# A change to a kernel

A Trainium2 kernel in raw Bass. Each change is traced through the code before it is run; then its result is given, and at the end why.

## The inputs

The reference program's inputs, by name, type and shape:

~~~text
L0_attn_x: float32 [4, 512, 256]
L0_attn_wq: float32 [256, 256]
L0_attn_bq: float32 [256]
L0_attn_wk: float32 [256, 256]
L0_attn_bk: float32 [256]
L0_attn_wv: float32 [256, 256]
L0_attn_bv: float32 [256]
L0_attn_wg: float32 [256, 256]
L0_attn_bg: float32 [256]
L0_attn_wo: float32 [256, 256]
L0_attn_bo: float32 [256]
L0_attn_gn_w: float32 [256]
L0_attn_gn_b: float32 [256]
L0_attn_gamma: float32 [16]
L0_ffn_gate_kernel: float32 [256, 8]
L0_ffn_w0_kernel: float32 [8, 256, 512]
L0_ffn_w1_kernel: float32 [8, 256, 512]
L0_ffn_wo_kernel: float32 [8, 512, 256]
L0_c: float32 [4, 256]
L0_wmod: float32 [256, 1536]
~~~

## The kernel

This version passes the check below. Parts that the changes do not touch are left out, as marked.

~~~python
from contextlib import ExitStack
import concourse.bass as bass
from concourse import mybir
F32 = mybir.dt.float32
F32R = mybir.dt.float32r
I32 = mybir.dt.int32
U32 = mybir.dt.uint32
ALU = mybir.AluOpType
ACT = mybir.ActivationFunctionType
AX = mybir.AxisListType
P = 128
B, S, D = 4, 512, 256
H, DH = 16, 16
FT = D // P
HPT = H // FT
NC = S // P
NTOK = B * S
E, F = 8, 512
KF = F // P
TOPK = 2
EPS = 1e-5
COMB, TOK, GB, ROW = D, D + E, D + E + 1, D + E + 1 + D
META = ROW - D
REGION = NTOK + P
PAD_ROW = E * REGION
N_TILES = (NTOK * TOPK + E * (P - 1)) // P
EARLY = 9
assert EARLY <= -(-((B - 2) * S * TOPK - E * (P - 1)) // P)
WE = FT * F * 2 + KF * D
CH = 64
NCH = S // CH
PAIRS = 4
SETS = 2
def front_items():
    per_batch = [("hT0", "act"), ("hT1", "act"), ("q0", "act"), ("q1", "act"), ("k0", "act"), ("k1", "act"),
                 ("v01", "dve"), ("kd01", "dve"), ("kd23", "dve"), ("v23", "dve"), ("g0", "act"), ("g1", "act")]
    per_batch += [(f"s{u}{j}", "dve") for u in range(SETS) for j in range(PAIRS)]
    g1 = ("g1", "act")
    last = [x for x in per_batch if x != g1] + [g1]
    return [(b, n, w) for b in range(B) for n, w in (last if b == B - 1 else per_batch)]
# ... lines 41 to 50 stand in the diff
            items += [(b, "stE", "dve"), (b, "stO", "dve")]
        if b == B - 1:
            items += [(b, "firsts", "dve"), (b, "fold", "dve")]
        if b >= 1:
            items += [(b - 1, "h2T0", "act"), (b - 1, "h2T1", "act"), (b - 1, "logits", "dve")]
    return items + [(B - 1, "rank", "dve")]
LATER = ("h2T0", "h2T1", "logits", "rank")
class Ring:
    def __init__(self, items, banks, full, drained):
        self.place = {(b, n): i for i, (b, n, _) in enumerate(items)}
        self.who = [w for _, _, w in items]
        self.banks, self.full, self.drained = banks, full, drained
    def bank(self, b, name):
        return self.banks[self.place[b, name] % len(self.banks)]
    def filled(self, b, name):
        return self.place[b, name] + 1
    def drain_of(self, i):
        w = self.who[i]
        return self.drained[w], self.who[:i + 1].count(w)
    def drains(self, b, name):
        return self.drain_of(self.place[b, name])
    def free(self, b, name, back=None):
        i = self.place[b, name] - (back or len(self.banks))
        return self.drain_of(i) if i >= 0 else None
def adaln_block(nc, x, wq, bq, wk, bk, wv, bv, wg, bg, wo, bo, gn_w, gn_b, gamma,
                gate_k, w0, w1, wo_e, c, wmod, out):
    ctx = ExitStack()
    with ctx:
        offset = {}
        def sb(name, shape, dt=F32):
            offset[name] = nc.sbuf_base
            return ctx.enter_context(nc.sbuf_tensor(name, shape, dt))
        def sem(name):
            return ctx.enter_context(nc.semaphore(name))
        ctx.enter_context(nc.allow_non_contiguous_dma(reason="small vectors"))
        routed = nc.dram_tensor("routed", [PAD_ROW + P, ROW], F32, kind="Internal").ap()
        gb_dram = nc.dram_tensor("gb_dram", [B, D], F32, kind="Internal").ap()
        gsc_dram = nc.dram_tensor("gsc_dram", [B, 3 * D], F32, kind="Internal").ap()
        xs = sb("xs", [P, B * NC, D])
        wq_s, wk_s, wv_s, wg_s, wo_s = (sb(n, [P, FT, D]) for n in ("wq_s", "wk_s", "wv_s", "wg_s", "wo_s"))
        gate_s = sb("gate_s", [P, FT, E])
        we = sb("we", [P, E, WE])
        wmod_s = we[:, E - 1, :].rearrange("p (k n) -> p k n", k=FT)
        bq_s, bk_s, bg_s, bgh_s, gnw_s, gnb_s, gcol = (
            sb(n, [P, FT]) for n in ("bq_s", "bk_s", "bg_s", "bgh_s", "gnw_s", "gnb_s", "gcol"))
        bv_bc, bo_bc = sb("bv_bc", [P, D]), sb("bo_bc", [P, D])
        gam_bc = sb("gam_bc", [P, H])
        ident, tri, ones, blkavg = (sb(n, [P, P]) for n in ("ident", "tri", "ones", "blkavg"))
        hmask = sb("hmask", [P, HPT])
        par, bqp, blk32 = sb("par", [P, 2]), sb("bqp", [P, 2, FT]), sb("blk32", [P, 2 * DH])
        erow_i, erow = sb("erow_i", [P, E], I32), sb("erow", [P, E])
        ebase_i, ebase = sb("ebase_i", [P, E], I32), sb("ebase", [P, E])
        tokid = sb("tokid", [P, B * NC], I32)
        modT = sb("modT", [P, 4, FT, B])
        saT, ca1T, sbT, cb1T = (modT[:, u, :, :] for u in range(4))
        ga_bc, sbcb = sb("ga_bc", [P, 2, D]), sb("sbcb", [P, 2 * D])
        dmask = sb("dmask", [P, PAIRS, FT, 2, CH])
        qdec = sb("qdec", [P, FT, CH + 1])
        kdec = sb("kdec", [P, H])
        gch = sb("gch", [P, FT, 2 * DH, NCH - 1])
        mhalf = sb("mhalf", [P, NC])
        mv1 = sb("mv1", [P, B * NC, 2])
        ve1, nm1, rs1, nmr1 = (sb(n, [P, B * NC]) for n in ("ve1", "nm1", "rs1", "nmr1"))
        xn = sb("xn", [P, NC, D])
        hT = sb("hT", [P, FT, S])
        parts = sb("parts", [P, FT, S])
        stm, state = (parts[:, u, 0:FT * 2 * DH * (NCH - 1)]
                      .rearrange("p (f d c) -> p f d c", f=FT, c=NCH - 1) for u in range(2))
        qT = parts
        kT, qd = sb("kT", [P, FT, S]), sb("qd", [P, FT, S])
        qeo = sb("qeo", [P, FT, NCH, 2, CH])
# ... lines 122 to 124 left out
        sm = sb("sm", [P, SETS, PAIRS, 2, FT, 2, CH])
# ... lines 126 to 128 left out
        gst, gmv, gav, gd, gd2, gve, grs, gA, gt, gB = (
            sb("gst", [P, FT, 2, 6]), sb("gmv", [P, FT, 2]), sb("gav", [P, FT, 2]), sb("gd", [P, FT]),
            sb("gd2", [P, FT]), sb("gve", [P, FT]), sb("grs", [P, FT]), sb("gA", [P, FT]),
            sb("gt", [P, FT]), sb("gB", [P, FT]))
# ... lines 133 to 175 left out
        meta.append(wv_s[:, :, :].rearrange("p k n -> p (k n)")[:, FT * D - META:])
# ... lines 177 to 180 left out
        front = Ring(front_items(), ps[2:6], sem("front_full"), {"act": sem("front_act"), "dve": sem("front_dve")})
        tail = Ring(tail_items(), ps[6:8], sem("tail_full"), {"act": sem("tail_act"), "dve": sem("tail_dve")})
# ... lines 183 to 195 left out
        ve1_ready, rstd1, shift1, ve2_ready, rstd2, grstd = sems("ve1_ready rstd1 shift1 ve2_ready rstd2 grstd")
# ... lines 197 to 199 left out
        gn_stat, gn_full, gn_dev, gn_ab, ro_ready, prod_ready = sems(
            "gn_stat gn_full gn_dev gn_ab ro_ready prod_ready")
# ... lines 202 to 205 left out
        pad_ready, pad_early, pad_out, tls_ready, table_pe, tab_ready = sems(
            "pad_ready pad_early pad_out tls_ready table_pe tab_ready")
# ... lines 208 to 219 left out
        def run_steps(eng, step, first=0):
# ... lines 221 to 223 left out
            eng.wait_ge(tab_ready, 4)
# ... lines 225 to 253 left out
        def wait(eng, pair):
            if pair is not None:
                eng.wait_ge(pair[0], pair[1])
# ... lines 257 to 264 left out
        def _(sp):
# ... lines 266 to 292 left out
            def store_x(b, done_sem):
                wait(sp, tail.drains(b, "wo23"))
# ... lines 295 to 321 left out
            sp.wait_ge(tab_ready, 2)
# ... lines 323 to 339 left out
            sp.wait_ge(tab_ready, 4)
# ... lines 341 to 354 left out
        def _(pool):
# ... lines 356 to 393 left out
            def group_power(b):
                wait(pool, tail.drains(b, "gn"))
# ... lines 396 to 409 left out
                                ALU.mult).then_inc(h2m_ready, 1)
                pool.wait_ge(h2m_ready, b + 1)
                g.tensor_tensor(hv, hv, sbcb[:, 0:D].unsqueeze(1).broadcast_to([P, NC, D]),
                                ALU.add).then_inc(h2_ready, 1)
            def scale_wo(b):
                if b:
                    pool.wait_ge(tail.full, tail.filled(b - 1, "wo23"))
                pool.wait_ge(ga_in[b % 2], 16 * (b // 2 + 1))
                g.tensor_tensor(wob[:, :, :], wo_s[:, :, :], ga_bc[:, b % 2:b % 2 + 1, :].broadcast_to([P, FT, D]),
                                ALU.mult).then_inc(wob_ready, 1)
            def add_bias(b):
                bog = ga_bc[:, b % 2:b % 2 + 1, :]
                pool.wait_ge(wob_ready, b + 1)
                g.tensor_tensor(bog, bog, bo_bc[:, :].unsqueeze(1), ALU.mult).then_inc(bog_ready, 1)
                xb = xs[:, NC * b:NC * b + NC, :]
                pool.wait_ge(xn_ready, NC * b + NC)
                pool.wait_ge(bog_ready, b + 1)
                g.tensor_tensor(xb, xb, bog.broadcast_to([P, NC, D]), ALU.add).then_inc(x1_ready, 1)
            def scatter(b, tiles):
                if 0 in tiles:
                    settle(pool, [(idx_ready, b + 1), (row_ready, b + 1), (gb_rows, 16 * NC * (b + 1)),
                                  (h2_ready, b + 1)], pool_passed)
                for t in tiles:
                    for k in range(TOPK):
                        g.indirect_dma_start(routed, bass.IndirectOffsetOnAxis(ap=idx[:, k, t:t + 1], axis=0),
                                             h2[:, t, :], None).then_inc(scattered, 16)
            pool.sem_inc(added_ok, 4)
            pool.wait_ge(const_ready, CONSTS)
            first_scale(0)
            for b in range(B):
                p = b - 1
                if p >= 0:
                    group_power(p)
                decay_q(b, 0)
                decay_q(b, 1)
                if p >= 1:
                    scatter(p - 1, range(NC))
                if p >= 0:
                    second_scale(p)
                if b == 0:
                    for later in range(1, B):
                        first_scale(later)
                    pool.wait_ge(wo_in, 16 * 2)
                scale_wo(b)
                add_bias(b)
                if p >= 0:
                    modulate(p)
            group_power(B - 1)
            scatter(B - 2, range(NC))
            second_scale(B - 1)
            def weights_lo(i, s):
                e = pool.value_load(table(i)[0:1, 1, bass.ds(i, 1)], min_val=0, max_val=E - 1)
                pool.wait_ge(w_hi_ready[1], i + (1 - EARLY))
                g.tensor_tensor(w_lo[1], expert_up(e, 1), w_hi[1].bitcast(F32), ALU.subtract)\
                    .then_inc(w_lo_ready[1], 1)
            def add_rows(i, s, first=False):
                if not first:
                    pool.wait_ge(added, 16 * i)
                    pool.sem_inc(added_ok, 1)
                settle(pool, [(y_done, i + 3)], pool_passed)
                g.indirect_dma_start(out, bass.IndirectOffsetOnAxis(
                    ap=meta[s % 4][:, TOK - D:TOK - D + 1].bitcast(I32), axis=0), ey[s % 2], None,
                    compute_op=ALU.add).then_inc(added, 16)
                if not (isinstance(i, int) and not EARLY <= i + 3 < N_TILES):
                    weights_lo(i + 3, s + 3)
            pool.wait_ge(x2_out, 16 * (B - 1))
            pool.wait_ge(prod_ready, FT * B)
            g.memset(tmpl, 0.0).then_inc(tmpl_zero, 1)
            pool.wait_ge(tmpl_zero, 1)
            g.iota(tmpl[:, TOK:TOK + 1].bitcast(I32), [[0, 1]], base=NTOK, channel_multiplier=1).then_inc(tmpl_ready, 1)
            for i in range(EARLY):
# ... lines 481 to 488 stand in the diff
            loops = (N_TILES - 3 - EARLY) // 4
            with pool.Fori(0, loops) as j:
                for s in range(EARLY, EARLY + 4):
                    add_rows(4 * j + s, s)
            for i in range(EARLY + 4 * loops, N_TILES):
                add_rows(i, i)
        @block.scalar
        def _(act):
            a = nc.scalar
            act.wait_ge(c_in, 16)
            a.activation(c_t, c_s, ACT.Tanh, scale=0.5).then_inc(tanh_c, 1)
            act.dma_start(bq_s[:, :], col(bq)).then_inc(bq_in, 16)
            for s, v in ((bk_s, bk), (bg_s, bg), (gnw_s, gn_w), (gnb_s, gn_b)):
                act.dma_start(s[:, :], col(v)).then_inc(small_in, 16)
            act.dma_start(bv_bc[:, :], bv.partition_broadcast(P)).then_inc(small_in, 16)
            act.dma_start(bo_bc[:, :], bo.partition_broadcast(P)).then_inc(small_in, 16)
            act.dma_start(gam_bc[:, :], gamma.partition_broadcast(P)).then_inc(small_in, 16)
            for ft in range(FT):
                act.dma_start(gcol[:, ft:ft + 1], gamma[ft * HPT:(ft + 1) * HPT].unsqueeze(1).unsqueeze(2)
                              .broadcast_to([HPT, DH, 1])).then_inc(small_in, 16)
            def normed(b):
                act.wait_ge(shift1, b + 1)
                if b:
                    act.wait_ge(tail.full, tail.filled(b - 1, "stO"))
                for t in range(NC):
                    i = NC * b + t
                    a.activation(xn[:, t, :], tile_of_x(i), ACT.Identity, scale=rs1[:, i:i + 1],
                                 bias=nmr1[:, i:i + 1]).then_inc(xn_ready, 1)
            def features(b):
                for ft in range(FT):
                    act.wait_ge(front.full, front.filled(b, f"hT{ft}"))
                    a.activation(hT[:, ft, :], front.bank(b, f"hT{ft}")[:, :], ACT.Identity,
                                 scale=ca1T[:, ft, b:b + 1], bias=saT[:, ft, b:b + 1])\
                        .then_inc(front.drained["act"], 1)
            def queries(b):
                for ft in range(FT):
                    act.wait_ge(front.full, front.filled(b, f"q{ft}"))
                    src = front.bank(b, f"q{ft}")[:, :]
                    a.activation(qT[:, ft, :], src, ACT.Identity, bias=bq_s[:, ft:ft + 1]).then_inc(qt_ready, 1)
                    for q in range(2):
                        last = a.activation(qeo[:, ft, :, q, :], src.rearrange("p (c n) -> p c n", c=NCH),
                                            ACT.Identity, scale=par[:, q:q + 1], bias=bqp[:, q, ft:ft + 1])
                    last.then_inc(front.drained["act"], 1)
            def keys(b, ft):
                act.wait_ge(front.full, front.filled(b, f"k{ft}"))
                a.activation(kT[:, ft, :], front.bank(b, f"k{ft}")[:, :], ACT.Identity,
                             bias=bk_s[:, ft:ft + 1]).then_inc(front.drained["act"], 1)
            def gate(b, ft):
                act.wait_ge(front.full, front.filled(b, f"g{ft}"))
                a.activation(z[:, ft, :], front.bank(b, f"g{ft}")[:, :], ACT.Identity,
                             bias=bg_s[:, ft:ft + 1]).then_inc(z_ready, 1)
                a.activation(th[:, ft, :], front.bank(b, f"g{ft}")[:, :], ACT.Tanh, scale=0.5,
                             bias=bgh_s[:, ft:ft + 1]).then_inc(z_ready, 1)
                act.wait_ge(z_ready, 2 * (FT * b + ft + 1))
                act.sem_inc(front.drained["act"], 1)
            def group_normed(b):
                act.wait_ge(gn_ab, b + 1)
                for ft in range(FT):
                    for r in range(2):
                        a.activation(ro[:, ft, :].rearrange("p (t r n) -> p t r n", r=2, n=CH)[:, :, r, :],
                                     ret_of(r, ft), ACT.Identity, scale=gA[:, ft:ft + 1],
                                     bias=gB[:, ft:ft + 1]).then_inc(ro_ready, 1)
            def h2_features(b, tiles=range(FT)):
                for ft in tiles:
                    act.wait_ge(tail.full, tail.filled(b, f"h2T{ft}"))
                    a.activation(h2T[b][:, ft, :], tail_bank(b, f"h2T{ft}")[:, :], ACT.Identity,
                                 scale=cb1T[:, ft, b:b + 1], bias=sbT[:, ft, b:b + 1]).then_inc(tail.drained["act"], 1)
            def second_normed(b):
                act.wait_ge(shift2, b + 1)
                if b:
                    act.wait_ge(scattered, SCATTERS * b)
# ... lines 560 to 605 left out
            def weights_hi(i, s, which):
                if isinstance(i, int) and i == EARLY:
                    act.wait_ge(tab_ready, 4)
# ... lines 609 to 613 left out
            def act_step(i, s, between=None):
                if not (isinstance(i, int) and not 0 <= i - 1 < N_TILES):
                    turn_back(i - 1, s - 1)
                if between is not None:
                    between()
# ... lines 619 to 629 left out
            act_step(3, 3, between=lambda: h2_features(b, [1]))
# ... lines 631 to 633 left out
        def _(dve):
# ... lines 635 to 641 left out
                def wait(self):
                    dve.wait_ge(self.s, self.k)
# ... lines 644 to 747 left out
            def states(b):
# ... lines 749 to 761 left out
                wait(dve, tail.drains(b, "stO"))
# ... lines 763 to 769 left out
            def masks(b, u):
                if u:
                    dve.wait_ge(z_done, FT * b + (1 if b == B - 1 else FT))
                for j in range(PAIRS):
# ... lines 774 to 788 left out
            def group_center(b):
                dve.wait_ge(gn_full, b + 1)
                gb_ = tail.bank(b, "gn")
# ... lines 792 to 794 left out
            def group_variance(b):
                dve.wait_ge(tail.full, tail.filled(b, "gn"))
                v.scalar_tensor_tensor(out=gve[:, :], in0=tail.bank(b, "gn")[:, 8:8 + FT], scalar=EPS,
                                       in1=gav[:, :, 1], op0=ALU.add, op1=ALU.add).then_inc(tail.drained["dve"], 1)
            def group_scale(b):
                dve.wait_ge(grstd, b + 1)
                tl.link(v.scalar_tensor_tensor(out=gA[:, :], in0=grs[:, :], scalar=0.5, in1=gnw_s[:, :],
                                               op0=ALU.mult, op1=ALU.mult))
                tl.link(v.tensor_tensor(gt[:, :], gav[:, :, 0], gA[:, :], ALU.mult))
                v.tensor_tensor(gB[:, :], gnb_s[:, :], gt[:, :], ALU.subtract).then_inc(gn_ab, 1)
            def gated(b):
                dve.wait_ge(z_done, FT * b + FT)
                for ft in range(FT):
                    dve.wait_ge(ro_ready, 2 * FT * b + 2 * ft + 2)
# ... lines 809 to 811 left out
            def attention_out(b):
                dve.wait_ge(x1_ready, b + 1)
                for n, t0 in (("wo01", 0), ("wo23", 2)):
# ... lines 815 to 818 left out
                    wait(dve, tail.drains(b, n))
# ... lines 820 to 826 left out
            def choose_top(b):
                wait(dve, tail.drains(b, "logits"))
# ... lines 829 to 855 left out
            def places(b):
                dve.wait_ge(tail.full, tail.filled(b, "rank"))
                rk = tail_bank(b, "rank")
# ... lines 859 to 863 left out
            def rows_of_tokens(b):
                wait(dve, tail.drains(b, "rank"))
# ... lines 866 to 887 left out
            def tiles_before(rnd):
                table_full(rnd, 1, "counts")
                ins = v.tensor_scalar(cnti[:, :], table_ps(rnd, "counts")[0:E, 0:1], float(P - 1) * rnd, None, ALU.add)
                if rnd:
                    tb.link(ins)
                else:
                    ins.then_inc(tail.drained["dve"], 1)
                    wait(dve, tail.drains(B - 1, "counts"))
# ... lines 896 to 898 left out
            def tile_columns(rnd):
# ... lines 900 to 904 left out
                else:
                    ins.then_inc(tail.drained["dve"], 1)
                    wait(dve, tail.drains(B - 1, "firsts"))
# ... lines 908 to 922 left out
            def table_rows(rnd):
# ... lines 924 to 928 left out
                v.tensor_scalar(tabi[rnd][:, 0, lo:hi], src[0:1, 128 + lo:128 + hi], float(PAD_ROW), None,
                                ALU.add).then_inc(tab_ready, 1)
                ins = v.tensor_copy(tabi[rnd][:, 1, lo:hi], src[0:1, 128 + N_TILES + lo:128 + N_TILES + hi])
                if rnd:
                    ins.then_inc(tab_ready, 1)
                else:
                    ins.then_inc(tail.drained["dve"], 1)
                    wait(dve, tail.drains(B - 1, "fold"))
                    dve.sem_inc(tab_ready, 1)
                dve.wait_ge(tab_ready, 2 * rnd + 2)
            for b in range(B):
                p, last = b - 1, b == B - 1
                if p >= 0:
# ... lines 942 to 950 left out
                    group_scale(p)
# ... lines 952 to 954 left out
                    attention_out(p)
                if last:
                    tiles_before(0)
                rows_k(b)
                rows_v(b, "v23", 2)
                fr.wait()
                if b == 0:
                    first_stats(1)
                states(b)
                if last:
                    tile_columns(0)
                if b == 0:
                    first_stats(2)
                gates(b, 0)
                masks(b, 0)
                if last:
                    table_rows(0)
                else:
                    gates(b, 1)
                if b == 0:
                    first_stats(3)
                masks(b, 1)
                if p >= 0:
                    take_logits(p)
                    choose_top(p)
                    choose_places(p)
                    choose_weights(p)
            def take_rows(i, s):
                dve.wait_ge(rt_full, i + 1)
                turned = ps[4][:, 0:D].rearrange("p (k n) -> p k n", k=FT)
                if early(i):
                    v.tensor_copy(rT[s % 2], turned).then_inc(rt_dve, 1)
                else:
                    v.tensor_copy(rT_hi[s % 2], turned).then_inc(rt_hi, 1)
                    dve.wait_ge(rt_hi, i + (1 - EARLY))
                    v.tensor_tensor(rT_lo[s % 2], turned, rT_hi[s % 2].bitcast(F32), ALU.subtract).then_inc(rt_dve, 1)
                dve.wait_ge(added_ok, i + 1)
                v.tensor_copy(meta[s % 4][:, :].bitcast(I32), rows[s % 2][:, D:ROW].bitcast(I32)).then_inc(row_used, 1)
            def silu_mul(i, s):
                dve.wait_ge(th_done, i + 1)
                v.scalar_tensor_tensor(out=eth[s % 2], in0=eth[s % 2], scalar=1.0, in1=up_ps[s % 2][0][:, :],
                                       op0=ALU.add, op1=ALU.mult).then_inc(in_done, 1)
            def hidden(i, s):
                dve.wait_ge(up1_full, i + 1)
                dve.wait_ge(in_done, 2 * i + 5)
                dve.wait_ge(it_full, i + 1)
                v.tensor_tensor(ein[s % 2], eth[s % 2], up_ps[s % 2][1][:, :], ALU.mult).then_inc(in_done, 1)
            def weighted(i, s):
                e = dve.value_load(table(i)[0:1, 1, bass.ds(i, 1)], min_val=0, max_val=E - 1)
                dve.wait_ge(dn_full, i + 3)
                dve.wait_ge(added_ok, i + 3)
                v.scalar_tensor_tensor(out=ey[s % 2], in0=down_ps,
                                       scalar=meta[s % 4][:, bass.ds(e, 1)], in1=meta[s % 4][:, GB - D:META],
                                       op0=ALU.mult, op1=ALU.mult).then_inc(y_done, 1)
            def weights_lo(i, s):
                e = dve.value_load(table(i)[0:1, 1, bass.ds(i, 1)], min_val=0, max_val=E - 1)
                dve.wait_ge(w_hi_ready[0], i + (1 - EARLY))
                v.tensor_tensor(w_lo[0], expert_up(e, 0), w_hi[0].bitcast(F32), ALU.subtract)\
                    .then_inc(w_lo_ready[0], 1)
            def dve_step(i, s, hidden_made=False):
                const = isinstance(i, int)
                if not hidden_made and not (const and not 0 <= i - 1 < N_TILES):
                    hidden(i - 1, s - 1)
                if not (const and not 0 <= i - 2 < N_TILES):
                    weighted(i - 2, s - 2)
                if not (const and not 0 <= i + 1 < N_TILES):
                    take_rows(i + 1, s + 1)
                if not (const and not 0 <= i < N_TILES):
                    silu_mul(i, s)
                if not (const and not EARLY <= i + 1 < N_TILES):
                    weights_lo(i + 1, s + 1)
            b = B - 1
# ... lines 1027 to 1046 stand in the diff
                dve_step(i, i, hidden_made=i == 2)
                if i == 3:
                    take_logits(b)
                    choose_top(b)
                    choose_places(b)
                    choose_weights(b)
                elif i == 4:
                    places(b)
                    rows_of_tokens(b)
                    tiles_of_experts(1)
                elif i == 5:
                    tiles_before(1)
                elif i == 6:
                    tile_columns(1)
                elif i == 7:
                    table_rows(1)
            run_steps(dve, dve_step, first=8)
        @block.tensor
        def _(pe):
            mm, tr = nc.tensor.matmul, nc.tensor.transpose
            pe.wait_ge(silu_ready, 1)
            pe.wait_ge(const_ready, CONSTS)
            for k in range(FT):
                last = tr(ps[4][:, k * B:(k + 1) * B], c_t[:, k * P:(k + 1) * P], ident[0:B, 0:B])
            last.then_inc(setup_pe, 1)
            pe.wait_ge(silu_ready, 2)
            pe.wait_ge(wmod_in, 16)
            def mod_columns(u, at):
                for m in range(FT):
                    for k in range(FT):
                        last = mm(ps[5][:, (u * FT + m) * B:(u * FT + m + 1) * B],
                                  wmod_s[:, k, at * D + m * P:at * D + (m + 1) * P], siluT[:, k, 0:B],
                                  start=k == 0, stop=k == FT - 1)
                return last
            mod_columns(0, 0)
            mod_columns(1, 1).then_inc(setup_pe, 1)
            pe.wait_ge(modT_ready, 2)
            def turn_x(b):
                for ft in range(FT):
                    n = f"hT{ft}"
                    if ft == 0:
                        pe.wait_ge(xn_ready, NC * b + NC)
                    wait(pe, front.free(b, n))
                    for t in range(NC):
                        last = tr(front.bank(b, n)[:, t * P:(t + 1) * P], xn[:, t, ft * P:(ft + 1) * P], ident[:, :])
                    last.then_inc(front.full, 1)
            def project(b, w, s, ft):
                n = f"{w}{ft}"
                wait(pe, front.free(b, n))
                for k in range(FT):
                    last = mm(front.bank(b, n)[:, :], s[:, k, ft * P:(ft + 1) * P], hT[:, k, :],
                              start=k == 0, stop=k == FT - 1)
                last.then_inc(front.full, 1)
            def rows_k(b):
                wait(pe, front.drains(b, "k1"))
                for n, c0 in (("kd01", 0), ("kd23", 2)):
                    wait(pe, front.free(b, n))
                    for c in range(2):
                        for ft in range(FT):
                            last = tr(front.bank(b, n)[:, c * D + ft * P:c * D + (ft + 1) * P],
                                      kT[:, ft, (c0 + c) * P:(c0 + c + 1) * P], ident[:, :])
                    last.then_inc(front.full, 1)
            def rows_v(b, n, t0):
                wait(pe, front.free(b, n))
                for t in range(2):
                    for k in range(FT):
                        last = mm(front.bank(b, n)[:, t * D:(t + 1) * D], hT[:, k, (t0 + t) * P:(t0 + t + 1) * P],
                                  wv_s[:, k, :], start=k == 0, stop=k == FT - 1)
                last.then_inc(front.full, 1)
            def state_parts(b):
                wait(pe, front.drains(b, "kd23"))
                wait(pe, front.drains(b, "v23"))
                for n in ("stE", "stO"):
                    wait(pe, tail_free(b, n))
                for t in range(NC):
                    for ft in range(FT):
                        for r in range(2 if t < NC - 1 else 1):
                            for j in range(PAIRS):
# ... lines 1125 to 1146 left out
            def from_states(b):
                pe.wait_ge(qd_ready, FT * b + FT)
                pe.wait_ge(state_ready, b + 1)
                pe.wait_ge(ro_ready, 2 * FT * b)
                for c in range(1, NCH):
                    r, t = c % 2, c // 2
                    for ft in range(FT):
                        for j in range(PAIRS):
# ... lines 1155 to 1158 left out
            def values(b, u):
                wait(pe, front.drains(b, f"s{u}{PAIRS - 1}"))
                for t in range(2):
                    for i in range(FT):
                        for q in range(2):
                            for r in range(2):
# ... lines 1165 to 1167 left out
                                for j in range(PAIRS):
# ... lines 1169 to 1174 left out
            def average(b):
                pe.wait_ge(gn_stat, b + 1)
                wait(pe, tail_free(b, "gn"))
                mm(tail.bank(b, "gn")[:, 0:2 * FT], blkavg[:, :], gmv[:, :, :].rearrange("p k m -> p (k m)"),
                   start=True, stop=True).then_inc(gn_full, 1)
            def average_dev(b):
                pe.wait_ge(gn_dev, b + 1)
                mm(tail.bank(b, "gn")[:, 8:8 + FT], blkavg[:, :], gd2[:, :], start=True, stop=True)\
                    .then_inc(tail.full, 1)
            def out_rows(b):
                pe.wait_ge(wob_ready, b + 1)
                pe.wait_ge(prod_ready, FT * b + FT)
                for n, t0 in (("wo01", 0), ("wo23", 2)):
                    wait(pe, tail_free(b, n))
                    for t in range(2):
                        for k in range(FT):
                            last = mm(tail.bank(b, n)[:, t * D:(t + 1) * D], ro[:, k, (t0 + t) * P:(t0 + t + 1) * P],
                                      wob[:, k, :], start=k == 0, stop=k == FT - 1)
                    last.then_inc(tail.full, 1)
# ... lines 1194 to 1201 left out
            def router(b):
                wait(pe, tail_free(b, "logits"))
                wait(pe, tail.drains(b, "h2T1"))
# ... lines 1205 to 1209 left out
            def rank(b):
                wait(pe, tail_free(b, "rank"))
                pe.wait_ge(msk_ready, b + 1)
                mv = msk[:, :, :].rearrange("p t e -> p (t e)")
                mm(tail_bank(b, "rank")[:, 0:NC * E], tri[:, :], mv, start=True, stop=True)
                mm(tail_bank(b, "rank")[:, 64:64 + NC * E], ones[:, :], mv, start=True, stop=True).then_inc(tail.full, 1)
            def counts(rnd):
                if rnd:
                    pe.wait_ge(pad_ready, 1)
                    dst, full = table_ps(1, "counts"), table_pe
                else:
                    pe.wait_ge(pad_early, 1)
                    wait(pe, tail_free(B - 1, "counts"))
                    dst, full = table_ps(0, "counts"), tail.full
                rows_so_far = carry[:, 0, :] if rnd else carry_early[:, :]
                mm(dst[0:E, 0:1], rows_so_far, ident[:, 0:1], start=True, stop=True).then_inc(full, 1)
# ... lines 1226 to 1228 left out
                    dst, full = table_ps(1, "firsts"), table_pe
                else:
                    wait(pe, tail_free(B - 1, "firsts"))
                    dst, full = table_ps(0, "firsts"), tail.full
                mm(dst[0:E, 1:2], tri[0:E, 0:E], tls[:, :], start=True, stop=True).then_inc(full, 1)
            def fold(rnd):
                pe.wait_ge(tls_ready, 2 * rnd + 2)
                if rnd:
                    dst, full = table_ps(1, "fold"), table_pe
                else:
                    wait(pe, tail_free(B - 1, "fold"))
                    dst, full = table_ps(0, "fold"), tail.full
                mm(dst[0:1, 128:128 + 2 * N_TILES], ones[0:E, 0:1], tab[:, :, :].rearrange("e a n -> e (a n)"),
                   start=True, stop=True).then_inc(full, 1)
            def turn_rows(i, s):
                pe.wait_ge(row_in[s % 2], 16 * row_loads(i, s))
                if not (isinstance(i, int) and i < 1):
                    pe.wait_ge(rt_dve, i)
                for k in range(FT):
                    last = tr(ps[4][:, k * P:(k + 1) * P], rows[s % 2][:, k * P:(k + 1) * P], ident[:, :])
                last.then_inc(rt_full, 1)
            turn_x(0)
            for k in range(FT):
                for m in range(4):
                    last = mm(ps[6][32 * m:32 * m + 32, 0:D], siluT[:, k, :],
                              wmod_s[:, k, 2 * D + m * D:2 * D + (m + 1) * D],
                              start=k == 0, stop=k == FT - 1, skip_group_check=True)
            mod_columns(2, 3)
            mod_columns(3, 4).then_inc(setup_pe, 1)
            pe.wait_ge(w_in, 16 * 4)
            for b in range(B):
                p, final = b - 1, b == B - 1
                wait(pe, front.drains(b, "hT1"))
                project(b, "q", wq_s, 0)
                if b == 0:
                    pe.wait_ge(mod2_ready, 2)
                project(b, "q", wq_s, 1)
                if p >= 1:
                    rank(p - 1)
                if p >= 0:
                    average(p)
                project(b, "k", wk_s, 0)
                if p >= 0:
                    average_dev(p)
                project(b, "k", wk_s, 1)
                rows_v(b, "v01", 0)
                if p >= 0:
                    out_rows(p)
                if final:
                    counts(0)
                rows_k(b)
                rows_v(b, "v23", 2)
                project(b, "g", wg_s, 0)
                if b == 0:
                    pe.wait_ge(setup_done, 1)
                    pe.wait_ge(wo_in, 16 * 2)
                state_parts(b)
                if not final:
                    project(b, "g", wg_s, 1)
                scores(b, 0, range(PAIRS))
                if final:
                    firsts(0)
                from_states(b)
                if final:
                    fold(0)
                if p >= 0:
                    turn_h2(p)
                scores(b, 1, (0, 1))
                scores(b, 1, (2, 3))
                if p >= 0:
                    router(p)
# ... lines 1300 to 1309 stand in the diff
            def up_early(i, s, e, which, done):
                for k in range(FT):
                    last = mm(up_ps[s % 2][which][:, :], rT[s % 2][:, k, :],
                              weights(e, (which * FT + k) * F, F), start=k == 0, stop=k == FT - 1)
                last.then_inc(done, 1)
            def up(i, s, which, done):
                dst = up_ps[s % 2][which][:, :]
                pe.wait_ge(w_hi_ready[which], i + (1 - EARLY))
                for k in range(FT):
                    mm(dst, rT_hi[s % 2][:, k, :], w_hi[which][:, k * F:(k + 1) * F], start=k == 0, stop=False)
                    mm(dst, rT_lo[s % 2][:, k, :], w_hi[which][:, k * F:(k + 1) * F], start=False, stop=False)
                pe.wait_ge(w_lo_ready[which], i + (1 - EARLY))
                for k in range(FT):
                    last = mm(dst, rT_hi[s % 2][:, k, :], w_lo[which][:, k * F:(k + 1) * F],
                              start=False, stop=k == FT - 1)
                last.then_inc(done, 1)
            def turn_hidden(i, s):
                pe.wait_ge(in_done, 2 * i + 6)
                pe.wait_ge(it_act, i + 1)
                for k in range(KF):
                    last = tr(ps[5][:, k * P:(k + 1) * P], ein[s % 2][:, k * P:(k + 1) * P], ident[:, :])
                last.then_inc(it_full, 1)
            def down(i, s):
                e = pe.value_load(table(i)[0:1, 1, bass.ds(i, 1)], min_val=0, max_val=E - 1)
                pe.wait_ge(it_act, i + 2)
                pe.wait_ge(y_done, i + 2)
                for k in range(KF):
                    last = mm(down_ps, eit[s % 2][:, k, :], weights(e, 2 * FT * F + k * D, D),
                              start=k == 0, stop=k == KF - 1)
                last.then_inc(dn_full, 1)
            def upward(i, s, e, which, full):
                if early(i):
                    up_early(i, s, e, which, full)
                else:
                    up(i, s, which, full)
            def pe_step(i, s, between=None, before_second=None, before_down=None):
                e = None
                const = isinstance(i, int)
                here = not (const and i >= N_TILES)
                before = not (const and not 0 <= i - 1 < N_TILES)
                if here:
                    if early(i):
                        e = pe.value_load(table(i)[0:1, 1, bass.ds(i, 1)], min_val=0, max_val=E - 1)
                    pe.wait_ge(rt_dve, i + 1)
                    pe.wait_ge(in_done, 2 * i + 2)
                    upward(i, s, e, 0, up0_full)
                if between is not None:
                    between()
                if before:
                    turn_hidden(i - 1, s - 1)
                if not (const and i + 1 >= N_TILES):
                    turn_rows(i + 1, s + 1)
                if before_second is not None:
                    before_second()
                if here:
                    upward(i, s, e, 1, up1_full)
                if before_down is not None:
                    before_down()
                if before:
                    down(i - 1, s - 1)
            b = B - 1
            pe.wait_ge(we_in, 16 * 3 * E)
# ... lines 1372 to 1389 stand in the diff
_INS = ["attn_x", "attn_wq", "attn_bq", "attn_wk", "attn_bk", "attn_wv", "attn_bv", "attn_wg", "attn_bg", "attn_wo",
        "attn_bo", "attn_gn_w", "attn_gn_b", "attn_gamma", "ffn_gate_kernel", "ffn_w0_kernel", "ffn_w1_kernel",
        "ffn_wo_kernel", "c", "wmod"]
def kernel(**inputs):
    import numpy as _np
    import concourse.bacc as _bacc
    from concourse import mybir as _mybir
    from concourse.bass_utils import run_bass_kernel_spmd as _run
    nc = _bacc.Bacc("TRN2", target_bir_lowering=False, num_devices=1)
    arrays, args = {}, []
    for name in _INS:
        a = _np.ascontiguousarray(inputs[f"L0_{name}"])
        arrays[f"in_{name}_dram"] = a
        args.append(nc.dram_tensor(f"in_{name}_dram", a.shape, _mybir.dt.from_np(a.dtype), kind="ExternalInput").ap())
    o = nc.dram_tensor("out_0_dram", [NTOK + P, D], F32, kind="ExternalOutput").ap()
    adaln_block(nc, *args, o)
    r = _run(nc, [arrays], core_ids=[0])
    return r.results[0]["out_0_dram"][:NTOK].reshape(B, S, D)
~~~

## The check

Each version is built for the chip and then run in the instruction-level simulator with its race detector on. The run must end, and the outputs must be finite and agree with the reference within bounds. A version can fail by a data race, a semaphore race, a deadlock, NaN or inf, wrong values, a read of memory that it has not written, or a refusal by the build. The simulator fills memory that was never written with NaN and refuses most reads of bytes that still belong to an earlier tile.

## Change 1, to the kernel above

~~~diff
--- before.py
+++ after.py
@@ -41,10 +41,11 @@
 def tail_items():
     items = []
     for b in range(B + 1):
-        if b >= 2:
-            items.append((b - 2, "rank", "dve"))
+        ranks = [(b - 2, "rank", "dve")] if b >= 2 else []
+        gn = [(b - 1, "gn", "dve")] if b >= 1 else []
+        items += ranks + gn if b < B else gn + ranks
         if b >= 1:
-            items += [(b - 1, n, "dve") for n in ("gn", "wo01", "wo23")]
+            items += [(b - 1, n, "dve") for n in ("wo01", "wo23")]
         if b == B - 1:
             items.append((b, "counts", "dve"))
         if b < B:
@@ -481,8 +482,8 @@
                 add_rows(i, i, first=i == 0)
                 if i == 2:
                     modulate(B - 1)
-                if i in (4, 5):
-                    scatter(B - 1, (2 * i - 8, 2 * i - 7))
+                if i in (2, 3):
+                    scatter(B - 1, (2 * i - 4, 2 * i - 3))
                 if i == EARLY - 4:
                     pool.wait_ge(tab_ready, 4)
             pool.wait_ge(x2_last, 16)
@@ -1027,20 +1028,20 @@
             dve.sem_inc(row_used, 2)
             dve.sem_inc(in_done, 4)
             dve.sem_inc(y_done, 2)
-            take_rows(0, 0)
             group_stats(b)
             group_center(b)
+            take_rows(0, 0)
             places(b - 1)
             gates(b, 1)
             group_variance(b)
+            group_scale(b)
             rows_of_tokens(b - 1)
-            group_scale(b)
             take_rows(1, 1)
             silu_mul(0, 0)
             gated(b)
             hidden(0, 0)
+            silu_mul(1, 1)
             attention_out(b)
-            silu_mul(1, 1)
             take_rows(2, 2)
             hidden(1, 1)
             for i in range(2, 8):
@@ -1300,10 +1301,6 @@
                 values(b, 0)
                 if not final:
                     turn_x(b + 1)
-                else:
-                    pe.wait_ge(tab_ready, 2)
-                    wait(pe, front.drains(b, f"s1{PAIRS - 1}"))
-                    turn_rows(0, 0)
                 values(b, 1)
             def weights(e, o, n):
                 return we[:, bass.ds(e, 1), o:o + n].rearrange("p a n -> p (a n)")
@@ -1372,18 +1369,23 @@
             pe.sem_inc(it_full, 2)
             pe.sem_inc(dn_full, 2)
             project(b, "g", wg_s, 1)
+            average(b)
             rank(b - 1)
-            average(b)
-            pe_step(0, 0, before_second=lambda: average_dev(b))
-            out_rows(b)
+            pe.wait_ge(tab_ready, 2)
+            wait(pe, front.drains(b, f"s1{PAIRS - 1}"))
+            turn_rows(0, 0)
+            average_dev(b)
+            pe_step(0, 0)
+            pe.wait_ge(ro_ready, 2 * FT * B)
             def banks_drained():
                 wait(pe, front.drains(b, "g1"))
-            pe_step(1, 1, between=banks_drained, before_down=lambda: wait(pe, tail.drains(b, "wo23")))
+            pe_step(1, 1, between=banks_drained, before_second=lambda: out_rows(b),
+                    before_down=lambda: wait(pe, tail.drains(b, "wo23")))
             pe_step(2, 2)
             pe_step(3, 3, between=lambda: turn_h2(b, [0]), before_second=lambda: turn_h2(b, [1]),
                     before_down=lambda: router(b))
             pe_step(4, 4, between=lambda: rank(b))
-            pe_step(5, 5, between=lambda: counts(1))
+            pe_step(5, 5, before_down=lambda: counts(1))
             pe_step(6, 6, between=lambda: firsts(1))
             pe_step(7, 7, between=lambda: fold(1))
             run_steps(pe, pe_step, first=8)
~~~

### Trace

1. Hunks in diff order.
 - `tail_items`: for b = B the pair becomes gn(3), rank(2). It was rank(2), gn(3). Touches tail banks ps[6:8] and the counts of `tail.full` and `tail.drained["dve"]`.
 - Pool early loop: `scatter(B - 1, ...)` moves from i = 4, 5 to i = 2, 3.
 - DVE tail: `take_rows(0, 0)` moves after `group_center`, `group_scale` goes before `rows_of_tokens`, and `silu_mul(1, 1)` goes before `attention_out`.
 - PE loop: the final-batch wait and `turn_rows(0, 0)` leave.
 - PE tail: `average` goes before `rank`; the removed waits and `turn_rows(0, 0)` come next, then `average_dev`. `out_rows` moves into `pe_step(1, 1)` with a new `ro_ready` wait, and `counts(1)` moves to `before_down` of step 5.

2. Ring places by hand.
 - b=0: 0, 1. b=1: 2 to 9. b=2: rank0 = 10 up to logits1 = 18. b=3: rank1 = 19, gn2 = 20, wo = 21 and 22, counts 23, stE/stO 24 and 25, firsts 26, fold 27, h2T 28 and 29, logits2 = 30.
 - Old tail: rank2 = 31, gn3 = 32. New tail: gn3 = 31, rank2 = 32. wo01 and wo23 of batch 3 stay at 33 and 34.
 - By parity gn3 now has ps[7] and rank2 has ps[6].
 - Places 0 to 30 hold six "act" items (h2T of batches 0 to 2), so 25 are "dve". `drain_of` therefore gives gn3 a value of 26 and rank2 a value of 27. Before, rank2 was 26 and gn3 was 27.
 - For b = 1, 2, 3 the expression `ranks + gn` keeps the former order.

3. Do PE fills follow the new order? `average(b)` increments `gn_full`, not `tail.full`; gn's `tail.full` increment is in `average_dev`. PE runs `average(b)`, `rank(b - 1)`, `turn_rows`, `average_dev(b)`. So `tail.full` reaches 32 by rank and 33 by average_dev, while `filled` says gn = 32 and rank = 33. The labels are swapped.
 DVE runs `places(b - 1)` first, which waits for 33, so both fills are complete. `group_variance`, later on the same engine, waits for 32 and runs after that. The swap only delays `places`; the data in both banks is ready.

4. Does that delay close a cycle? `average_dev` needs `gn_dev`, made by `group_center` on DVE before `take_rows(0, 0)`. `take_rows(0, 0)` needs `rt_full` 1 from `turn_rows(0, 0)`, which PE issues before `average_dev`. `turn_rows(0, 0)` needs `tab_ready` 2 and the s1 drains, both produced inside DVE's batch loop, and the `row_in` load, whose `row_used` comes from `dve.sem_inc(row_used, 2)` ahead of `group_stats`. No cycle there.

5. Do DVE drains follow the new order? gn's drain is the increment in `group_variance`: `.then_inc(tail.drained["dve"], 1)`. The rank drain's line is left out, but `rows_of_tokens` begins with `wait(dve, tail.drains(b, "rank"))` on its own engine, and `places` is the printed function that reads `rk = tail_bank(b, "rank")`. The increment thus belongs to `places`, as take_logits and choose_top pair for logits.
 DVE order in the tail is `places(b - 1)`, `gates(b, 1)`, `group_variance(b)`, `group_scale(b)`, `rows_of_tokens(b - 1)`. So 26 comes from `places` and 27 from `group_variance`, while the ring assigns 26 to gn and 27 to rank.
 `rows_of_tokens` waits for 27 after `group_variance`, so it does not hang.

6. Who else waits for gn's drain? Pool: `def group_power(b): wait(pool, tail.drains(b, "gn"))`, now 26 for b = 3. The body is left out, but `group_scale` waits `grstd` and reads `grs`, so this step turns `gve` into `grs`. Its printed guard is this one wait.
 With 26 met by `places`, Pool may read `gve` while DVE is still in `gates(3, 1)` or has not run `group_variance`, which writes `gve[:, :]`. Before the change the value was 27, which only `group_variance` supplied, after places' 26. Batches 0 to 2 keep rank then gn in both list and DVE order, so only the last trip is exposed.
 Could Pool be ordered otherwise? The calls before `group_power(B - 1)` are `add_bias(3)` and `modulate(2)`, whose printed waits (`wob_ready`, `xn_ready`, `bog_ready`, `h2m_ready`) concern earlier work. Nothing printed depends on `group_variance(3)`. The Trainium skill's overview page says engines run in parallel and synchronize only through semaphores, so DVE's write and Pool's read of `gve` are unordered. Read early, `gve` would still hold batch 2's variance: stale, finite data.

7. PE's tail banks. wo01(3) at place 33 reuses ps[7] after gn3's drain value 26, also too early as a label. But `pe.wait_ge(ro_ready, 2 * FT * B)` (16) comes earlier and follows `gn_ab`, thus `group_scale` and `group_variance`. Closed. wo23 on ps[6] waits 27, after places.

8. Pool's scatter at i = 2. It needs `idx_ready` 4 from `rows_of_tokens(3)`, after DVE's `dve_step(4)`, whose `take_rows(5)` needs `added_ok` 6. Pool starts with 4, and add_rows(1) and add_rows(2) give 5 and 6 before the scatter. That meets it exactly. `take_rows(6)` needs 7, from add_rows(3), after DVE has released the scatter. `modulate(B - 1)` precedes it at i = 2. No hang.

9. DVE `silu_mul(1, 1)` now sits before `attention_out`. `in_done` runs 4, 5 (silu 0), 6 (hidden 0), 7 (silu 1), and `hidden(1, 1)` waits 7. `th_done` 2 needs the first upward product of step 1, which PE issues before `out_rows`. The order agrees on both engines.

10. `counts(1)` in step 5 comes after the second product and before `down(4)`. DVE's `tiles_before(1)` follows `dve_step(5)`, which needs from PE only work issued before that point. The bank of `table_ps(1, ...)` is left out, so no claim is made on it.

11. Forecast. The hang suspicions close. The remaining fault is the swapped drain order: Pool's `group_power(3)` is released by the rank drain and reads `gve` unordered with `group_variance`. A race detector should meet that before any output comparison sees stale variances. The residual doubt is the unseen body of `group_power` and of `places`.

Verdict before the run: it fails with a data race (chance of passing: 9 in 100).

### Result

The version failed with a data race.

~~~text
RaceCondition: Single-core race (core 0)
READ(gve) without proper synchronization with prior op WRITE(gve) which is DVE instruction #381, but this READ is only synchronized with DVE instructions through #379.
Prior Instruction I-2407 : DVE TensorScalarPtr wait:S[tail_full]>=32 out=[dt.float32@gve_set:[[2, 128], [1, 2]]] in=[dt.float32@ps7_set+8:[[512, 128], [1, 2]], 0.00001, dt.float32@gav_set+1:[[4, 128], [2, 2]]] op0=AluOpType.add reverse0=False op1=AluOpType.add reverse1=False apply_transpose=False is_tensor_scalar_addr=False is_scalar_tensor_tensor=True is_tensor_tensor_scan=False negate_second_output=False  update:S[tail_dve]++1
Current Instruction I-716 :  PL TensorTensor wait:S[tail_dve]>=26 out=[dt.float32@grs_set:[[2, 128], [1, 2]]] in=[dt.float32@gve_set:[[2, 128], [1, 2]], dt.float32@mhalf_set:[[4, 128], [1, 2]]] op=AluOpType.pow  update:S[grstd]++1
~~~

## Trying a fix

Step 6 found this: I-716 is `group_power` reading `gve` at `tail_dve` 26, and I-2407, DVE #381, is its writer, `group_variance`. Its `tail_full` wait of 32 is step 3's swapped fill. Only `tail_items` contradicts both engines' rank-first order, so restoring its order corrects both counts.

~~~diff
--- before.py
+++ after.py
@@ -44,5 +44,5 @@
         ranks = [(b - 2, "rank", "dve")] if b >= 2 else []
         gn = [(b - 1, "gn", "dve")] if b >= 1 else []
-        items += ranks + gn if b < B else gn + ranks
+        items += ranks + gn
         if b >= 1:
             items += [(b - 1, n, "dve") for n in ("wo01", "wo23")]
~~~

Rank of batch 2 takes place 31, fill 32 and drain 26; gn of batch 3 takes place 32, fill 33 and drain 27. PE and DVE complete them in that order, and `average` may still precede `rank` because the two banks differ. The remaining risk is hidden: `out_rows` now runs inside step 1, where left-out row loads or shared buffers might still depend on its former place. Chance of passing: 73 in 100.

The patched version passed the check.

The run confirms that rank-first places agree with the fills and drains; the patched version was not run on a chip. The patch cures the fault: 27, which `group_power(B - 1)` now waits for, is the count made by `group_variance`. It gives up the `tail_items` hunk alone. The doubt about step 1 rested on left-out row loads and buffers; this run met no fault there. The check asked for no other mend.

## Why change 1 failed

The rule comes from the code's own counting in `drain_of`: a wait for value n covers an entry only if that entry's drain is among the first n increments of its engine's semaphore, which holds when the drains happen in list order. Before the change the list put rank ahead of gn, as DVE drains them, and that agreement protected `gve`. The Trainium skill's overview says engines meet only through semaphores, so on a chip Pool could take batch 2's stale variance (not run).

The trace in hindsight. The forecast before the run was right, by the right cause. Steps 5 and 6 decided it and hold.

Step 5 inferred the increment in `places` from left-out lines, and step 6 the body of `group_power`; the message confirms the `gve` read and fits the inference about `places`. Step 8's source of `idx_ready` also rests on left-out lines. The patched version keeps the Pool, DVE and PE moves of steps 4 and 8 to 10, so the check found no fault in them together; no run tested one of them alone.

To carry over. When entries of a ring list that yields cumulative semaphore values are reordered, or the increments that it counts are, recount each entry's value and compare it with the order in which the draining engine actually issues its increments, then with every other engine that waits on them.
